# Second half of the shared expert moved behind the routed-expert pipeline, with its PSUM bank guards and the output tail re-ordered

A Trainium2 kernel in raw Bass, reviewed for correctness before it was run.

## The reference

~~~python
import numpy as np
import jax
import jax.numpy as jnp
def _softmax(x, axis=-1):
    return jax.nn.softmax(x, axis=axis)
def _gelu(x):
    return jax.nn.gelu(x, approximate=True)
def _silu(x):
    return jax.nn.silu(x)
def _sigmoid(x):
    return jax.nn.sigmoid(x)
def _layernorm(x, axis=-1, eps=1e-05):
    m = jnp.mean(x, axis=axis, keepdims=True)
    v = jnp.var(x, axis=axis, keepdims=True)
    return (x - m) / jnp.sqrt(v + eps)
def _scatter_add(tgt, idx, src, axis=0):
    return tgt.at[idx].add(src)
def _segment_sum(src, seg, n):
    return jax.ops.segment_sum(src, seg, n)
kernel_name = 'mk_xattn_ffn_d1_seqx_r8_160c64'
def setup_inputs(seed: int=0):
    np.random.seed(seed)
    _w = jnp.asarray
    def _rec_inputs():
        import jax
        import jax.numpy as jnp
        _rk = jax.random.key(seed)
        x = 7.22e-05 + 1 * jax.random.normal(jax.random.fold_in(_rk, 1), (4, 256, 256), jnp.float32)
        _lenS = 256 - jax.random.randint(jax.random.fold_in(_rk, 7), (4,), 0, max(1, 256 // 4) + 1, jnp.int32)
        _lenS2 = 256 - jax.random.randint(jax.random.fold_in(_rk, 8), (4,), 0, max(1, 256 // 4) + 1, jnp.int32)
        _ctx_1024P = jax.random.normal(jax.random.fold_in(_rk, 11), (4, 16, 128), jnp.float32)
        _ctx_1024c = jax.random.dirichlet(jax.random.fold_in(_rk, 511), 0.3 * jnp.ones((16,), jnp.float32), (4, 256))
        _ctx_1024t = jnp.einsum('bsk,bkd->bsd', _ctx_1024c, _ctx_1024P)
        _ctx_1024t = _ctx_1024t * jax.lax.rsqrt(jnp.mean(jnp.square(_ctx_1024t)) + 1e-12) * 0.953939
        ctx_1024 = 2.81802e-05 + 1.00001 * (_ctx_1024t + 0.3 * jax.random.normal(jax.random.fold_in(_rk, 611), (4, 256, 128), jnp.float32))
        return (x, ctx_1024)
    x, ctx_1024 = _rec_inputs()
    def _L0_xattn_setup():
        import jax, jax.numpy as jnp
        import numpy as np
        key = jax.random.key(seed)
        ks = jax.random.split(key, 6)
        B, L, N, C, D = (8, 64, 256, 128, 128)
        return {'teacher_logits': jax.random.normal(ks[0], (B, L, N), dtype=jnp.float32), 'teacher_features': jax.random.normal(ks[1], (B, N, C), dtype=jnp.float32), 'Wq': jax.random.normal(ks[2], (D, C), dtype=jnp.float32) * (1.0 / np.sqrt(C)), 'bq': jnp.zeros((D,), dtype=jnp.float32), 'Wk': jax.random.normal(ks[3], (D, C), dtype=jnp.float32) * (1.0 / np.sqrt(C)), 'bk': jnp.zeros((D,), dtype=jnp.float32)}
    _L0_xattn_all = _L0_xattn_setup()
    _L0_xattn_in = {k: v for k, v in _L0_xattn_all.items() if k in ('Wq', 'bq', 'Wk', 'bk')}
    del _L0_xattn_all
    def _L0_ffn_setup():
        import jax, jax.numpy as jnp
        import numpy as np
        N_EXPERTS = 8
        TOP_K = 2
        C = 256
        H = 128
        HS = 256
        B, T = (1, 64)
        SCALE = 0.02
        key = jax.random.key(seed)
        ks = jax.random.split(key, 10)
        x = jax.random.normal(ks[0], (B, T, C), dtype=jnp.float32)
        gate_w = jax.random.normal(ks[1], (N_EXPERTS, C), dtype=jnp.float32) * SCALE
        w_gate = jax.random.normal(ks[2], (N_EXPERTS, H, C), dtype=jnp.float32) * SCALE
        w_up = jax.random.normal(ks[3], (N_EXPERTS, H, C), dtype=jnp.float32) * SCALE
        w_down = jax.random.normal(ks[4], (N_EXPERTS, C, H), dtype=jnp.float32) * SCALE
        sh_gate = jax.random.normal(ks[5], (HS, C), dtype=jnp.float32) * SCALE
        sh_up = jax.random.normal(ks[6], (HS, C), dtype=jnp.float32) * SCALE
        sh_down = jax.random.normal(ks[7], (C, HS), dtype=jnp.float32) * SCALE
        se_gate_w = jax.random.normal(ks[8], (1, C), dtype=jnp.float32) * SCALE
        return {'x': x, 'gate_w': gate_w, 'w_gate': w_gate, 'w_up': w_up, 'w_down': w_down, 'sh_gate': sh_gate, 'sh_up': sh_up, 'sh_down': sh_down, 'se_gate_w': se_gate_w}
    _L0_ffn_all = _L0_ffn_setup()
    _L0_ffn_in = {k: v for k, v in _L0_ffn_all.items() if k in ('gate_w', 'w_gate', 'w_up', 'w_down', 'sh_gate', 'sh_up', 'sh_down', 'se_gate_w')}
    del _L0_ffn_all
    return {'x': x, 'ctx_1024': ctx_1024, 'L0_xattn_Wq': _L0_xattn_in['Wq'], 'L0_xattn_bq': _L0_xattn_in['bq'], 'L0_xattn_Wk': _L0_xattn_in['Wk'], 'L0_xattn_bk': _L0_xattn_in['bk'], 'L0_ffn_gate_w': _L0_ffn_in['gate_w'], 'L0_ffn_w_gate': _L0_ffn_in['w_gate'], 'L0_ffn_w_up': _L0_ffn_in['w_up'], 'L0_ffn_w_down': _L0_ffn_in['w_down'], 'L0_ffn_sh_gate': _L0_ffn_in['sh_gate'], 'L0_ffn_sh_up': _L0_ffn_in['sh_up'], 'L0_ffn_sh_down': _L0_ffn_in['sh_down'], 'L0_ffn_se_gate_w': _L0_ffn_in['se_gate_w']}
def reference(x, ctx_1024, L0_xattn_Wq, L0_xattn_bq, L0_xattn_Wk, L0_xattn_bk, L0_ffn_gate_w, L0_ffn_w_gate, L0_ffn_w_up, L0_ffn_w_down, L0_ffn_sh_gate, L0_ffn_sh_up, L0_ffn_sh_down, L0_ffn_se_gate_w):
    import jax
    import jax.numpy as jnp
    def _L0_xattn_ref(teacher_logits, teacher_features, Wq, bq, Wk, bk):
        import jax, jax.numpy as jnp
        import numpy as np
        query = jnp.einsum('bnc,dc->bnd', teacher_features, Wq) + bq
        key = jnp.einsum('bnc,dc->bnd', teacher_features, Wk) + bk
        energy = jnp.einsum('bnd,bmd->bnm', query, key)
        attention = jax.nn.softmax(energy, axis=-1)
        x_m = jnp.einsum('bln,bmn->blm', teacher_logits, attention)
        return x_m
    def _L0_ffn_ref(x, gate_w, w_gate, w_up, w_down, sh_gate, sh_up, sh_down, se_gate_w):
        import jax, jax.numpy as jnp
        import numpy as np
        N_EXPERTS = 8
        TOP_K = 2
        C = 256
        H = 128
        HS = 256
        B, T = (1, 64)
        SCALE = 0.02
        Bb, Tt, Cc = x.shape
        xf = x.reshape(-1, Cc)
        scores = xf @ gate_w.T
        ew, ei = jax.lax.top_k(scores, TOP_K)
        ew = jax.nn.softmax(ew, axis=-1)
        x1 = jax.nn.silu(jnp.einsum('td,ehd->teh', xf, w_gate))
        x3 = jnp.einsum('td,ehd->teh', xf, w_up)
        expert_out = jnp.einsum('teh,edh->ted', x1 * x3, w_down)
        onehot = jax.nn.one_hot(ei, N_EXPERTS, dtype=ew.dtype)
        comb = jnp.einsum('ta,tae->te', ew, onehot)
        routed = jnp.einsum('te,ted->td', comb, expert_out)
        shared = jax.nn.silu(xf @ sh_gate.T) * (xf @ sh_up.T) @ sh_down.T
        sgate = jax.nn.sigmoid(xf @ se_gate_w.T)
        return (routed + sgate * shared).reshape(Bb, Tt, Cc)
    x = x + _L0_xattn_ref(_layernorm(x, axis=-1), ctx_1024, L0_xattn_Wq, L0_xattn_bq, L0_xattn_Wk, L0_xattn_bk)
    x = x + _L0_ffn_ref(_layernorm(x, axis=-1), L0_ffn_gate_w, L0_ffn_w_gate, L0_ffn_w_up, L0_ffn_w_down, L0_ffn_sh_gate, L0_ffn_sh_up, L0_ffn_sh_down, L0_ffn_se_gate_w)
    return x
_drawn_inputs = setup_inputs
def setup_inputs(seed=0):
    import zlib
    import numpy as np
    out = dict(_drawn_inputs(seed))
    spreads = {'L0_xattn_bq': (0.0, 0.1), 'L0_xattn_bk': (0.0, 0.8)}
    factors = {'L0_ffn_gate_w': 8.0,
     'L0_ffn_w_gate': 8.0,
     'L0_ffn_w_up': 8.0,
     'L0_ffn_w_down': 8.0,
     'L0_ffn_sh_gate': 8.0,
     'L0_ffn_sh_up': 8.0,
     'L0_ffn_sh_down': 8.0,
     'L0_ffn_se_gate_w': 8.0}
    for name, (base, spread) in spreads.items():
        noise = np.random.default_rng([zlib.crc32(name.encode()), seed]).standard_normal(out[name].shape)
        drawn = base * np.exp(spread * noise) if base else spread * noise
        out[name] = jnp.asarray(drawn.astype(out[name].dtype))
    for name, factor in factors.items():
        out[name] = (out[name] * factor).astype(out[name].dtype)
    return out
~~~

## The kernel before

This version passed the check below.

Parts that the change does not touch are left out, as marked.

~~~python
from contextlib import ExitStack
import numpy as np
import concourse.bass as bass
from concourse import mybir
P = 128
B = 4
L = 256
D = 128
E = 8
LT = L // P
KT = L // P
NT = B * LT
HB = 2
N = HB * L
HALVES = B // HB
SH = 2
UNITS = E + SH
R = E + 2
WU = 3 * L
EPS = 1e-5
WARM = 7
STAGES = 5
EROWS = B * L + P
ROW = L + 8
BLOCKS = 2 * B * L // P + E - 1
PAIRS = (BLOCKS + 1) // 2
JB = 2 * PAIRS
NXG = 6
NY = 3
PLACES = 2 * B * L
RSQRT_SEED = float(0x5F1FFFF9)
RSQRT_STEPS = 9
RSQRT_A, RSQRT_B = 0.703952253, 2.38924456
# ... lines 34 to 38 left out
ALU = mybir.AluOpType
ACT = mybir.ActivationFunctionType
AX = mybir.AxisListType
def xattn_moe_kernel(nc, proj, x, router, ffn, slots_dram, routed_dram, out):
    with ExitStack() as ctx:
        def sb(name, shape, dt=F32):
            return ctx.enter_context(nc.sbuf_tensor(name, shape, dt))
        def sem(name):
            return ctx.enter_context(nc.semaphore(name))
        bank = [ctx.enter_context(nc.psum_tensor(f"bank{i}", [P, 512], F32)) for i in range(8)]
# ... lines 49 to 118 left out
        place = sb("place", [P, JB], I32)
        sh_hi = sb("sh_hi", [P, SH, N], F32R)
        sh_lo = sb("sh_lo", [P, SH, N], F32R)
        xg = sb("xg", [P, NXG, ROW])
        xg_hi = sb("xg_hi", [P, 2, KT, 2, P], F32R)
# ... lines 124 to 149 left out
        sh_gate_ready, sh_up_ready = sem("sh_gate_ready"), sem("sh_up_ready")
        sh_silu_ready, sh_act_ready = sem("sh_silu_ready"), sem("sh_act_ready")
        sh_hi_ready, sh_lo_ready = sem("sh_hi_ready"), sem("sh_lo_ready")
        sh_out_ready, base_ready = sem("sh_out_ready"), sem("base_ready")
        xgT_ready, xg_hi_ready, xg_lo_ready = sem("xgT_ready"), sem("xg_hi_ready"), sem("xg_lo_ready")
        gu_ready, r_silu_ready, r_act_ready = sem("gu_ready"), sem("r_silu_ready"), sem("r_act_ready")
        actT_ready, r_hi_ready, r_lo_ready = sem("actT_ready"), sem("r_hi_ready"), sem("r_lo_ready")
        y_ready, y_stored, place_ready = sem("y_ready"), sem("y_stored"), sem("place_ready")
        y_sent = [sem(f"y_sent{i}") for i in range(NY)]
        out_ready, out_stored = sem("out_ready"), sem("out_stored")
# ... lines 160 to 168 left out
        CTX = [(0, L), (L, N), (N, B * L)]
        UNIT_ORDER = [E, E + 1] + list(range(E))
        SPLIT_AT = {u: i for i, u in enumerate(UNIT_ORDER)}
        Q_PS = [bank[0][:, 0:L], bank[1][:, 0:L], bank[2][:, :]]
        K_PS = [bank[0][:, L:N], bank[1][:, L:N], bank[3][:, :]]
        XT_BANK = [bank[6], bank[7], bank[0], bank[7]]
        E_BANK = [bank[4], bank[5], bank[1], bank[2]]
        PT_BANK = [bank[6], bank[3], bank[0], bank[7]]
        XM_BANK = [bank[4], bank[5], bank[1], bank[2]]
        XNT_BANK = [bank[6], bank[3], bank[0], bank[7]]
        SCORE_BANK, PREFIX_BANK = bank[4], bank[5]
        SH_GATE = [[bank[6], bank[1]], [bank[0], bank[1]]]
        SH_UP = [[bank[3], bank[2]], [bank[7], bank[2]]]
        SH_OUT = [[bank[6], bank[3]], [bank[0], bank[7]]]
        XG_BANK = [bank[6], bank[3]]
        GU_BANK = [bank[1], bank[2]]
        ACTT_BANK = [bank[4], bank[5]]
        Y_BANK = [bank[0], bank[7]]
# ... lines 187 to 198 left out
        def _(sp):
# ... lines 200 to 223 left out
            for i in range(NY):
                mine = [p for p in range(PAIRS) if p % NY == i]
                sp.wait_ge(y_sent[i], 16 * sum(blocks_in(p) for p in mine))
            for i in range(NT):
# ... lines 228 to 234 left out
        def _(pool):
# ... lines 236 to 258 left out
            def send_y(j):
                p, k = j // 2, j % 2
                pool.wait_ge(y_stored, p + 1)
                pool.wait_ge(place_ready, p + 1)
                pool.indirect_dma_start(
# ... lines 264 to 267 left out
            pool.wait_ge(zeros_ready, 1)
            pool.affine_select(out=ident[:], in_=zeros[:, 0:P], compare_op=ALU.not_equal, fill=1.0, base=0,
                               pattern=[[-1, P]], channel_multiplier=1).then_inc(ident_ready, 1)
            pool.iota(iota8[:], pattern=[[0, 2 * LT], [1, E]], base=0, channel_multiplier=0,
                      allow_small_or_imprecise_dtypes=True)
            pool.affine_select(out=before[:], in_=zeros[:, 0:P], compare_op=ALU.is_ge, fill=1.0, base=0,
                               pattern=[[-1, P]], channel_multiplier=1)
            pool.iota(tally[:, 0, LT, :], pattern=[[EROWS // P, E]], base=0, channel_multiplier=0,
                      allow_small_or_imprecise_dtypes=True)
            pool.iota(no_region[:], pattern=[[-(EROWS // P), E]], base=0, channel_multiplier=0,
                      allow_small_or_imprecise_dtypes=True)
            pool.iota(block_no[:], pattern=[[1, JB]], base=0, channel_multiplier=0,
                      allow_small_or_imprecise_dtypes=True)
            pool.iota(block_row[:], pattern=[[P, JB]], base=0, channel_multiplier=0,
                      allow_small_or_imprecise_dtypes=True)
            pool.iota(lane[:], pattern=[[0, 1]], base=0, channel_multiplier=1,
                      allow_small_or_imprecise_dtypes=True)
            then(pool.memset(rows[:, :, :, L:ROW], 0.0))
            pool.iota(rows[:, :, :, L].bitcast(I32), pattern=[[2 * P, NT], [1, 2]], base=0,
                      channel_multiplier=2).then_inc(const_ready, 1)
            pool.wait_ge(router_in, 16)
# ... lines 289 to 308 left out
        def _(act):
# ... lines 310 to 347 left out
            def routing_tanh(h):
                act.wait_ge(margin_ready, (h + 1) * HB)
                half = slice(h * HB * LT, (h + 1) * HB * LT)
                act.activation(tanh_sb[:, half], margin[:, half], ACT.Tanh, scale=0.5).then_inc(tanh_ready, 1)
            def shared_silu(h, u):
                act.wait_ge(sh_gate_ready, h * SH + u + 1)
                act.activation(sh_silu[:, u, :], SH_GATE[h][u][:, :], ACT.Silu).then_inc(sh_silu_ready, 1)
            def shared_hi(h, u):
                act.wait_ge(sh_act_ready, h * SH + u + 1)
                if h:
                    act.wait_ge(sh_out_ready, h)
                act.copy(sh_hi[:, u, :], sh_act[:, u, :]).then_inc(sh_hi_ready, 1)
            def gathered_hi(p):
                act.wait_ge(xgT_ready, p + 1)
                if p >= 2:
                    act.wait_ge(gu_ready, p - 1)
                n = blocks_in(p)
                act.copy(xg_hi[:, p % 2, :, 0:n, :], XG_BANK[p % 2][:, :].rearrange(
                    "p (k b n) -> p k b n", k=KT, b=2)[:, :, 0:n, :]).then_inc(xg_hi_ready, 1)
            def routed_silu(p):
                act.wait_ge(gu_ready, p + 1)
                if p >= 2:
                    act.wait_ge(r_act_ready, p - 1)
                n = blocks_in(p)
                act.activation(r_silu[:, p % 2, 0:n, :], tiles(GU_BANK[p % 2])[:, 0:n, 0:P],
                               ACT.Silu).then_inc(r_silu_ready, 1)
            def routed_hi(p):
                act.wait_ge(actT_ready, p + 1)
                if p >= 2:
                    act.wait_ge(y_ready, p - 1)
                n = blocks_in(p)
                act.copy(r_hi[:, p % 2, 0:n, :], ACTT_BANK[p % 2][:, 0:n * P].rearrange(
                    "p (b n) -> p b n", b=n)).then_inc(r_hi_ready, 1)
            def store_y(p):
                act.wait_ge(y_ready, p + 1)
                if p >= NY:
                    mine = [q for q in range(p) if q % NY == p % NY]
                    act.wait_ge(y_sent[p % NY], 16 * sum(blocks_in(q) for q in mine))
                n = blocks_in(p)
                act.copy(y_sb[:, p % NY, 0:n, :], tiles(Y_BANK[p % 2])[:, 0:n, :]).then_inc(y_stored, 1)
            act.wait_ge(warm_ready, 1)
            load_table(ACT.Exp)
            store_qk(0)
            store_xT(0)
            store_qk(1)
            exps(0)
            store_xT(1)
            store_qk(2)
            exps(1)
            split_hi(0)
            store_xT(2)
            store_probT(0)
            store_xT(3)
            exps(2)
            store_probT(1)
            exps(3)
            split_hi(1)
            store_probT(2)
            load_table(ACT.Silu)
            split_hi(2)
            store_xnT_hi(0)
            store_probT(3)
            store_xnT_hi(1)
            second_rows(0)
            second_rows(1)
            split_hi(3)
            split_hi(4)
            store_xnT_hi(2)
            second_rows(2)
            shared_silu(0, 0)
            store_xnT_hi(3)
            second_rows(3)
            shared_hi(0, 0)
            shared_silu(0, 1)
            shared_hi(0, 1)
            routing_tanh(0)
            for i in range(5, UNITS):
                split_hi(i)
            routing_tanh(1)
            for u in range(SH):
                shared_silu(1, u)
            for u in range(SH):
                shared_hi(1, u)
            gathered_hi(0)
            gathered_hi(1)
            for p in range(PAIRS):
                routed_silu(p)
                if p + 2 < PAIRS:
                    gathered_hi(p + 2)
                if p >= 1:
                    store_y(p - 1)
                routed_hi(p)
            store_y(PAIRS - 1)
        @block.vector
        def _(dve):
            steps = [0]
            def then(ins):
                steps[0] += 1
                ins.then_inc(dve_step, 1)
                dve.wait_ge(dve_step, steps[0])
            def rsqrt(m, y, i0, i1):
                n = slice(i0, i1)
                v, s, t = veps[:, n], seed[:, n], yy[:, n]
                then(dve.tensor_scalar(v, m[:, n, 1], EPS, None, ALU.add))
                then(dve.tensor_scalar(s, v.bitcast(I32), 1, None, ALU.logical_shift_right))
                then(dve.tensor_scalar(y[:, n].bitcast(I32), s, -1.0, RSQRT_SEED, ALU.mult, ALU.add))
                for a, c in ((-RSQRT_A, RSQRT_A * RSQRT_B), (-0.5, 1.5)):
                    c = -RSQRT_B if a != -0.5 else c
                    then(dve.scalar_tensor_tensor(t, y[:, n], a, y[:, n], ALU.mult, ALU.mult))
                    then(dve.tensor_tensor(t, t, v, ALU.mult))
                    c = RSQRT_A * RSQRT_B if a != -0.5 else 1.5
                    then(dve.scalar_tensor_tensor(y[:, n], t, c, y[:, n], ALU.add, ALU.mult))
            def moments(src, st, m, b):
                for i in range(b * LT, (b + 1) * LT):
                    last = dve.bn_stats(st[:, i, :], src[:, i, :])
                then(last)
                for i in range(b * LT, (b + 1) * LT):
                    last = dve.bn_aggr(m[:, i, :], st[:, i, :])
                then(last)
            def moments1(b):
                dve.wait_ge(x_in[b], 16)
                moments(x_sb, stats, mv, b)
            def row_max(b):
                dve.wait_ge(energy_ready, b + 1)
                dve.reduce_max(nmax[:, b * LT:(b + 1) * LT], tiles(E_BANK[b]), AX.X,
                               negate=True).then_inc(nmax_ready, 1)
            def normalise(b):
                dve.wait_ge(exp_ready, b + 1)
                then(dve.reciprocal(rsum[:, b * LT:(b + 1) * LT], psums[:, b * LT:(b + 1) * LT]))
                for t in range(LT):
                    i = b * LT + t
                    last = dve.tensor_scalar(pexp[:, b, t, :], pexp[:, b, t, :], rsum[:, i:i + 1], None, ALU.mult)
                last.then_inc(prob_ready, 1)
            def norm1():
                rsqrt(mv, rstd, 0, NT)
                dve.tensor_tensor(shift[:], mv[:, :, 0], rstd[:], ALU.mult).then_inc(shift_ready, 1)
            def add_attention(b):
                dve.wait_ge(xr_ready, b + 1)
                dve.wait_ge(xm_ready, b + 1)
                for t in range(LT):
                    i = b * LT + t
                    last = dve.scalar_tensor_tensor(x1[:, i, :], tiles(XM_BANK[b])[:, t, :], rstd[:, i:i + 1],
                                                    xr[:, i, :], ALU.mult, ALU.add)
                last.then_inc(x1_ready, 1)
            def moments2(b):
                dve.wait_ge(x1_ready, b + 1)
                moments(x1, stats2, mv2, b)
            def norm2(b):
                for i in range(b * LT, (b + 1) * LT):
                    last = dve.tensor_scalar(rows[:, i, 0, 0:L], x1[:, i, :], mv2[:, i, 0:1], rstd2[:, i:i + 1],
                                             ALU.subtract, ALU.mult)
                last.then_inc(xn_ready, 1)
            def store_xnT_lo(b):
                dve.wait_ge(xnT_hi_ready, b + 1)
                cols = slice(b * L, (b + 1) * L)
                dve.tensor_tensor(xnT_lo[:, :, cols], tiles(XNT_BANK[b]), xnT_hi[:, :, cols].bitcast(F32),
                                  ALU.subtract).then_inc(xnT_lo_ready, 1)
            def top_two(b):
                both = slice(b * LT, (b + 1) * LT)
                dve.wait_ge(score_ready, b + 1)
                dve.tensor_reduce(score[:, both], scores_of(b).rearrange("p (t i r) -> p t r i", t=LT, i=2), AX.X,
# ... lines 509 to 563 left out
            def shares(h):
                dve.wait_ge(tanh_ready, h + 1)
                half = slice(h * HB * LT, (h + 1) * HB * LT)
                dve.tensor_scalar(sgate[:, half], tanh_sb[:, half, 1], 0.5, 0.5, ALU.mult, ALU.add)
                dve.tensor_scalar(share0[:, half], tanh_sb[:, half, 0], 0.5, 0.5, ALU.mult, ALU.add)
                then(dve.tensor_scalar(share1[:, half], tanh_sb[:, half, 0], -0.5, 0.5, ALU.mult, ALU.add))
            def shared_act(h, u):
                dve.wait_ge(sh_silu_ready, h * SH + u + 1)
                dve.wait_ge(sh_up_ready, h * SH + u + 1)
                dve.tensor_tensor(sh_act[:, u, :], SH_UP[h][u][:, :], sh_silu[:, u, :],
                                  ALU.mult).then_inc(sh_act_ready, 1)
            def shared_lo(h, u):
                dve.wait_ge(sh_hi_ready, h * SH + u + 1)
                dve.tensor_tensor(sh_lo[:, u, :], sh_act[:, u, :], sh_hi[:, u, :].bitcast(F32),
                                  ALU.subtract).then_inc(sh_lo_ready, 1)
            def base(h):
                dve.wait_ge(sh_out_ready, h + 1)
                for t in range(HB * LT):
                    i = h * HB * LT + t
                    last = dve.scalar_tensor_tensor(x1[:, i, :], tiles(SH_OUT[h][t // 2])[:, t % 2, :],
                                                    sgate[:, i:i + 1], x1[:, i, :], ALU.mult, ALU.add)
                last.then_inc(base_ready, 1)
            def gathered_lo(p):
                dve.wait_ge(xg_hi_ready, p + 1)
# ... lines 588 to 597 left out
            def routed_act(p):
# ... lines 599 to 602 left out
                dve.tensor_tensor(r_act[:, p % 2, 0:n, :], tiles(GU_BANK[p % 2])[:, 0:n, P:2 * P],
                                  r_silu[:, p % 2, 0:n, :], ALU.mult).then_inc(r_act_ready, 1)
            def routed_lo(p):
                dve.wait_ge(r_hi_ready, p + 1)
                n = blocks_in(p)
                dve.tensor_tensor(r_lo[:, p % 2, 0:n, :], ACTT_BANK[p % 2][:, 0:n * P].rearrange(
                    "p (b n) -> p b n", b=n), r_hi[:, p % 2, 0:n, :].bitcast(F32),
                                  ALU.subtract).then_inc(r_lo_ready, 1)
            def finish(i):
                dve.wait_ge(back_in[i], 16)
                then(dve.scalar_tensor_tensor(x1[:, i, :], back[:, i, 0, :], share0[:, i:i + 1], x1[:, i, :],
                                              ALU.mult, ALU.add))
                dve.scalar_tensor_tensor(x1[:, i, :], back[:, i, 1, :], share1[:, i:i + 1], x1[:, i, :],
                                         ALU.mult, ALU.add).then_inc(out_ready, 1)
            dve.memset(unread_in[:], 0.0)
            dve.memset(warm[:], 0.0).then_inc(warm_ready, 1)
            dve.memset(ones[:], 1.0)
            dve.memset(ones8[:], 1.0)
            moments1(0)
            moments1(1)
            row_max(0)
            moments1(2)
            row_max(1)
            moments1(3)
            normalise(0)
            norm1()
            normalise(1)
            row_max(2)
            add_attention(0)
            moments2(0)
            row_max(3)
            add_attention(1)
            moments2(1)
            normalise(2)
            rsqrt(mv2, rstd2, 0, 2 * LT)
            dve.wait_ge(const_ready, 1)
            norm2(0)
            norm2(1)
            normalise(3)
            store_xnT_lo(0)
            add_attention(2)
            moments2(2)
            rsqrt(mv2, rstd2, 2 * LT, 3 * LT)
            norm2(2)
            store_xnT_lo(1)
            top_two(0)
            add_attention(3)
            moments2(3)
            rsqrt(mv2, rstd2, 3 * LT, 4 * LT)
            norm2(3)
            slots(0)
            store_xnT_lo(2)
            top_two(1)
            slots(1)
            shared_act(0, 0)
            shared_lo(0, 0)
            store_xnT_lo(3)
            top_two(2)
            slots(2)
            shared_act(0, 1)
            shared_lo(0, 1)
            top_two(3)
            slots(3)
            block_table()
            shares(0)
            base(0)
            block_ends()
            shares(1)
            shared_act(1, 0)
            shared_act(1, 1)
            shared_lo(1, 0)
            shared_lo(1, 1)
            base(1)
            gathered_lo(0)
            places(0)
            gathered_lo(1)
            places(1)
            for p in range(PAIRS):
                routed_act(p)
                if p + 2 < PAIRS:
                    gathered_lo(p + 2)
                    places(p + 2)
                routed_lo(p)
            for i in range(NT):
                finish(i)
        @block.tensor
        def _(pe):
            def transpose4(dst, src):
                for k in range(KT):
                    for t in range(LT):
                        last = pe.transpose(dst[:, k, t * P:(t + 1) * P], src[:, t, k * P:(k + 1) * P], ident[:])
                return last
            def project(i):
                c0, c1 = CTX[i]
                pe.wait_ge(proj_in[i], 16)
                pe.matmul(Q_PS[i], wqT, ctxT[:, c0:c1], start=True, stop=True).then_inc(qk_ready, 1)
                pe.matmul(K_PS[i], wkT, ctxT[:, c0:c1], start=True, stop=True).then_inc(qk_ready, 1)
            def transpose_x(b):
                pe.wait_ge(x_in[b], 16)
                if b == 3:
                    pe.wait_ge(xT_stored, 2)
                transpose4(tiles(XT_BANK[b]), x_sb[:, b * LT:(b + 1) * LT, :]).then_inc(xT_ready, 1)
            def energy(b):
                pe.wait_ge(q_stored, min(b, 2) + 1)
                pe.wait_ge(k_stored, min(b, 2) + 1)
                for t in range(LT):
                    n = b * L + t * P
                    last = pe.matmul(tiles(E_BANK[b])[:, t, :], qT[:, n:n + P], kT[:, b * L:(b + 1) * L],
                                     start=True, stop=True)
                last.then_inc(energy_ready, 1)
            def transpose_prob(b):
                pe.wait_ge(prob_ready, b + 1)
                pe.wait_ge(xT_stored, (1, 2, 3, 4)[b])
                transpose4(tiles(PT_BANK[b]), pexp[:, b]).then_inc(probT_ready, 1)
            def attend(b):
                pe.wait_ge(xT_stored, b + 1)
                pe.wait_ge(probT_stored, b + 1)
                for t in range(LT):
                    for k in range(KT):
                        last = pe.matmul(tiles(XM_BANK[b])[:, t, :], xT[:, b, k, t * P:(t + 1) * P],
                                         probT[:, b % 2, k, :], start=(k == 0), stop=(k == KT - 1))
                last.then_inc(xm_ready, 1)
            def warm_up(n):
                for _ in range(n):
                    pe.matmul(bank[3][:, :], warm[:, 0:P], warm[:], start=True, stop=True)
            def transpose_xn(b):
                pe.wait_ge(xn_ready, b + 1)
                pe.wait_ge(probT_stored, b + 1)
                transpose4(tiles(XNT_BANK[b]), rows[:, b * LT:(b + 1) * LT, 0, :]).then_inc(xnT_ready, 1)
            def route(b):
                pe.wait_ge(router_split, 1)
                pe.wait_ge(x1_ready, 1)
                pe.wait_ge(xnT_lo_ready, b + 1)
                if b:
                    pe.wait_ge(score_read, b)
                for t in range(LT):
                    cols = slice(b * L + t * P, b * L + (t + 1) * P)
                    parts = [(a, k) for k in range(KT) for a in (xnT_lo, xnT_hi)]
                    for i, (a, k) in enumerate(parts):
                        last = pe.matmul(scores_of(b)[:, t * 2 * R:(t + 1) * 2 * R], a[:, k, cols],
                                         router_parts[:, k].rearrange("p i r -> p (i r)"),
                                         start=(i == 0), stop=(i == len(parts) - 1))
                last.then_inc(score_ready, 1)
            def prefix(b):
                pe.wait_ge(const_ready, 1)
                pe.wait_ge(x1_ready, 2)
                pe.wait_ge(picked_ready, b + 1)
                if b:
                    pe.wait_ge(prefix_read, b)
                i0, i1, end = b * LT, b * LT + 1, (b + 1) * LT
                pe.matmul(prefix_of(i0, end), ones[:], tally[:, b, LT:, :].broadcast_to([P, LT, E]), start=True,
                          stop=False)
                pe.matmul(prefix_of(i1, end), ones[:], tally[:, b, 0, :], start=False, stop=False)
                last = pe.matmul(prefix_of(i0, end), before[:], tally[:, b, 0:LT, :], start=False, stop=True)
                if b == B - 1:
                    pe.matmul(prefix_of(NT, NT + 1), ones[:], no_region[:], start=True, stop=False)
                    for t in range(LT + 1):
                        pe.matmul(prefix_of(NT, NT + 1), ones[:], tally[:, b, t, :], start=False, stop=(t == LT))
                    for t in range(LT + 1):
                        last = pe.matmul(prefix_of(NT + 1, NT + 2), ones[:], tally[:, b, t, :], start=(t == 0),
                                         stop=(t == LT))
                last.then_inc(prefix_ready, 1)
            def shared_hidden(h, u, kind, ps):
                unit = E + u
                for i, (w, a, ready) in enumerate(((ffn_hi, xnT_hi, xnT_hi_ready), (ffn_lo, xnT_hi, xnT_hi_ready),
                                                   (ffn_hi, xnT_lo, xnT_lo_ready))):
                    pe.wait_ge(ready, (h + 1) * HB)
                    for k in range(KT):
                        c = k * L + kind * P
                        last = pe.matmul(ps[:, :], w[:, unit, c:c + P], a[:, k, h * N:(h + 1) * N],
                                         start=(i == 0 and k == 0), stop=(i == 2 and k == KT - 1))
                return last
            def shared_gate(h, u):
                pe.wait_ge(ffn_split, u + 1)
                if h == 0:
                    pe.wait_ge(x1_ready, 2 + u)
                elif u == 1:
                    pe.wait_ge(sh_act_ready, 2)
                shared_hidden(h, u, 0, SH_GATE[h][u]).then_inc(sh_gate_ready, 1)
            def shared_up(h, u):
                if h == 0:
                    pe.wait_ge(x1_ready, 3 + u)
                shared_hidden(h, u, 1, SH_UP[h][u]).then_inc(sh_up_ready, 1)
            def shared_down(h):
                pe.wait_ge(sh_lo_ready, (h + 1) * SH)
                for t in range(HB * LT):
                    for u in range(SH):
                        for a, w in ((sh_hi, ffn_hi), (sh_hi, ffn_lo), (sh_lo, ffn_hi)):
                            last = pe.matmul(tiles(SH_OUT[h][t // 2])[:, t % 2, :], a[:, u, t * P:(t + 1) * P],
                                             w[:, E + u, 2 * L:3 * L], start=(u == 0 and a is sh_hi and w is ffn_hi),
                                             stop=(u == SH - 1 and a is sh_lo))
                last.then_inc(sh_out_ready, 1)
            def gather_T(p):
                if p < 2:
                    pe.wait_ge(base_ready, 1)
                else:
                    pe.wait_ge(xg_lo_ready, p - 1)
                ps = XG_BANK[p % 2][:, :].rearrange("p (k b n) -> p k b n", k=KT, b=2)
                for b in range(blocks_in(p)):
                    j = 2 * p + b
                    pe.wait_ge(xg_in[j % NXG], 16 * (j // NXG + 1))
                    for k in range(KT):
                        last = pe.transpose(ps[:, k, b, :], xg[:, j % NXG, k * P:(k + 1) * P], ident[:])
                last.then_inc(xgT_ready, 1)
            chosen = [None] * JB
            def routed_hidden(p):
                if p < 2:
                    pe.wait_ge(sh_act_ready, 4)
                else:
                    pe.wait_ge(r_act_ready, p - 1)
                pe.wait_ge(xg_lo_ready, p + 1)
                for b in range(blocks_in(p)):
                    j = 2 * p + b
                    chosen[j] = pe.value_load(expert_of[0:1, j:j + 1], min_val=0, max_val=E)
                    u = bass.ds(chosen[j], 1)
                    for i, (w, a) in enumerate(((ffn_hi, xg_hi), (ffn_lo, xg_hi), (ffn_hi, xg_lo))):
                        for k in range(KT):
                            last = pe.matmul(tiles(GU_BANK[p % 2])[:, b, :], a[:, p % 2, k, b, :],
                                             w[:, u, k * L:(k + 1) * L].rearrange("p o n -> p (o n)"),
                                             start=(i == 0 and k == 0), stop=(i == 2 and k == KT - 1))
                last.then_inc(gu_ready, 1)
            def act_T(p):
                pe.wait_ge(r_act_ready, p + 1)
                if p < 2:
                    pe.wait_ge(table_ready, 1)
                else:
                    pe.wait_ge(r_lo_ready, p - 1)
                for b in range(blocks_in(p)):
                    last = pe.transpose(ACTT_BANK[p % 2][:, b * P:(b + 1) * P], r_act[:, p % 2, b, :], ident[:])
                last.then_inc(actT_ready, 1)
            def routed_down(p):
                if p < 2:
                    pe.wait_ge(base_ready, 2)
                else:
                    pe.wait_ge(y_stored, p - 1)
                pe.wait_ge(r_lo_ready, p + 1)
                for b in range(blocks_in(p)):
                    u = bass.ds(chosen[2 * p + b], 1)
                    for i, (a, w) in enumerate(((r_hi, ffn_hi), (r_hi, ffn_lo), (r_lo, ffn_hi))):
                        last = pe.matmul(tiles(Y_BANK[p % 2])[:, b, :], a[:, p % 2, b, :],
                                         w[:, u, 2 * L:3 * L].rearrange("p o n -> p (o n)"), start=(i == 0), stop=(i == 2))
                last.then_inc(y_ready, 1)
            pe.wait_ge(warm_ready, 1)
            warm_up(WARM)
            project(0)
            pe.wait_ge(ident_ready, 1)
            transpose_x(0)
            project(1)
            energy(0)
            transpose_x(1)
            energy(1)
            project(2)
            transpose_x(2)
            energy(2)
            transpose_prob(0)
            attend(0)
            transpose_x(3)
            energy(3)
            transpose_prob(1)
            attend(1)
            transpose_prob(2)
            attend(2)
            transpose_xn(0)
            route(0)
            transpose_prob(3)
            attend(3)
            transpose_xn(1)
            route(1)
            shared_gate(0, 0)
            prefix(0)
            transpose_xn(2)
            shared_up(0, 0)
            prefix(1)
            route(2)
            shared_gate(0, 1)
            transpose_xn(3)
            prefix(2)
            shared_up(0, 1)
            route(3)
            shared_down(0)
            prefix(3)
            for u in range(SH):
                shared_gate(1, u)
                shared_up(1, u)
            shared_down(1)
            pe.wait_ge(table_ready, 1)
            pe.wait_ge(ffn_split, UNITS)
            gather_T(0)
            gather_T(1)
            for p in range(PAIRS):
                routed_hidden(p)
                if p + 2 < PAIRS:
                    gather_T(p + 2)
                if p >= 1:
                    routed_down(p - 1)
                act_T(p)
            routed_down(PAIRS - 1)
def kernel(x, ctx_1024, L0_xattn_Wq, L0_xattn_bq, L0_xattn_Wk, L0_xattn_bk, L0_ffn_gate_w, L0_ffn_w_gate,
           L0_ffn_w_up, L0_ffn_w_down, L0_ffn_sh_gate, L0_ffn_sh_up, L0_ffn_sh_down, L0_ffn_se_gate_w):
    import concourse.bacc as bacc
    from concourse.bass_utils import run_bass_kernel_spmd
    def rows(a):
        return np.asarray(a, dtype=np.float32)
    ctxT = rows(ctx_1024).reshape(B * L, D).T
    proj = np.concatenate([rows(L0_xattn_bq)[:, None], rows(L0_xattn_bk)[:, None], rows(L0_xattn_Wq).T,
                           rows(L0_xattn_Wk).T, ctxT], axis=1)
    router = np.concatenate([rows(L0_ffn_gate_w), rows(L0_ffn_se_gate_w), np.zeros((1, L), np.float32)], axis=0)
    router = router.T.reshape(KT, P, R).transpose(1, 0, 2)
    def hidden_blocks(experts, shared):
        w = np.concatenate([rows(experts), rows(shared).reshape(SH, P, L)], axis=0)
        return w.reshape(UNITS, P, KT, P).transpose(0, 3, 2, 1)
    gate = hidden_blocks(L0_ffn_w_gate, L0_ffn_sh_gate)
    up = hidden_blocks(L0_ffn_w_up, L0_ffn_sh_up)
    hidden = np.stack([gate, up], axis=3).reshape(UNITS, P, KT * 2 * P)
    down = np.concatenate([rows(L0_ffn_w_down), rows(L0_ffn_sh_down).reshape(L, SH, P).transpose(1, 0, 2)], axis=0)
    ffn = np.concatenate([hidden, down.transpose(0, 2, 1)], axis=2)
    nc = bacc.Bacc("TRN2", target_bir_lowering=False, num_devices=1)
    arrays = {"proj": proj, "x": rows(x).reshape(NT, P, L), "router": router, "ffn": ffn}
    arrays = {name: np.ascontiguousarray(a) for name, a in arrays.items()}
    args = [nc.dram_tensor(name, a.shape, F32, kind="ExternalInput").ap() for name, a in arrays.items()]
    out = nc.dram_tensor("out", (NT, P, L), F32, kind="ExternalOutput").ap()
    slots_dram = nc.dram_tensor("slots_dram", ((E + 1) * EROWS, ROW), F32, kind="Internal").ap()
    routed_dram = nc.dram_tensor("routed_dram", (PLACES, L), F32, kind="Internal").ap()
    xattn_moe_kernel(nc, *args, slots_dram, routed_dram, out)
    result = run_bass_kernel_spmd(nc, [arrays], core_ids=[0]).results[0]["out"]
    return np.ascontiguousarray(result.reshape(B, L, L))
~~~

## The change

The shared expert's work for the second half of the tokens no longer stands in front of the routed blocks. It runs after the last routed pair, where it can fill the time spent sending routed rows to DRAM and reading them back. The guards on the shared PSUM banks are adjusted: the routed stages wait only for the first half, and the late shared matmuls wait for the last routed reads. On the vector engine the final accumulations of the first four row tiles are interleaved with the late shared steps, and the other four follow `base(1)`.

~~~diff
--- before.py
+++ after.py
@@ -423,12 +423,8 @@
             routing_tanh(0)
             for i in range(5, UNITS):
                 split_hi(i)
             routing_tanh(1)
-            for u in range(SH):
-                shared_silu(1, u)
-            for u in range(SH):
-                shared_hi(1, u)
             gathered_hi(0)
             gathered_hi(1)
             for p in range(PAIRS):
                 routed_silu(p)
@@ -437,8 +433,12 @@
                 if p >= 1:
                     store_y(p - 1)
                 routed_hi(p)
             store_y(PAIRS - 1)
+            for u in range(SH):
+                shared_silu(1, u)
+            for u in range(SH):
+                shared_hi(1, u)
         @block.vector
         def _(dve):
             steps = [0]
             def then(ins):
@@ -667,13 +667,8 @@
             shares(0)
             base(0)
             block_ends()
             shares(1)
-            shared_act(1, 0)
-            shared_act(1, 1)
-            shared_lo(1, 0)
-            shared_lo(1, 1)
-            base(1)
             gathered_lo(0)
             places(0)
             gathered_lo(1)
             places(1)
@@ -682,9 +677,18 @@
                 if p + 2 < PAIRS:
                     gathered_lo(p + 2)
                     places(p + 2)
                 routed_lo(p)
-            for i in range(NT):
+            for u in range(SH):
+                shared_act(1, u)
+            for i in range(LT):
+                finish(i)
+            for u in range(SH):
+                shared_lo(1, u)
+            for i in range(LT, HB * LT):
+                finish(i)
+            base(1)
+            for i in range(HB * LT, NT):
                 finish(i)
         @block.tensor
         def _(pe):
             def transpose4(dst, src):
@@ -775,10 +779,11 @@
             def shared_gate(h, u):
                 pe.wait_ge(ffn_split, u + 1)
                 if h == 0:
                     pe.wait_ge(x1_ready, 2 + u)
-                elif u == 1:
-                    pe.wait_ge(sh_act_ready, 2)
+                else:
+                    pe.wait_ge(r_act_ready, PAIRS)
+                    pe.wait_ge(y_stored, PAIRS)
                 shared_hidden(h, u, 0, SH_GATE[h][u]).then_inc(sh_gate_ready, 1)
             def shared_up(h, u):
                 if h == 0:
                     pe.wait_ge(x1_ready, 3 + u)
@@ -806,9 +811,9 @@
                 last.then_inc(xgT_ready, 1)
             chosen = [None] * JB
             def routed_hidden(p):
                 if p < 2:
-                    pe.wait_ge(sh_act_ready, 4)
+                    pe.wait_ge(sh_act_ready, 2)
                 else:
                     pe.wait_ge(r_act_ready, p - 1)
                 pe.wait_ge(xg_lo_ready, p + 1)
                 for b in range(blocks_in(p)):
@@ -831,9 +836,9 @@
                     last = pe.transpose(ACTT_BANK[p % 2][:, b * P:(b + 1) * P], r_act[:, p % 2, b, :], ident[:])
                 last.then_inc(actT_ready, 1)
             def routed_down(p):
                 if p < 2:
-                    pe.wait_ge(base_ready, 2)
+                    pe.wait_ge(base_ready, 1)
                 else:
                     pe.wait_ge(y_stored, p - 1)
                 pe.wait_ge(r_lo_ready, p + 1)
                 for b in range(blocks_in(p)):
@@ -880,12 +885,8 @@
             shared_up(0, 1)
             route(3)
             shared_down(0)
             prefix(3)
-            for u in range(SH):
-                shared_gate(1, u)
-                shared_up(1, u)
-            shared_down(1)
             pe.wait_ge(table_ready, 1)
             pe.wait_ge(ffn_split, UNITS)
             gather_T(0)
             gather_T(1)
@@ -896,8 +897,12 @@
                 if p >= 1:
                     routed_down(p - 1)
                 act_T(p)
             routed_down(PAIRS - 1)
+            for u in range(SH):
+                shared_gate(1, u)
+                shared_up(1, u)
+            shared_down(1)
 def kernel(x, ctx_1024, L0_xattn_Wq, L0_xattn_bq, L0_xattn_Wk, L0_xattn_bk, L0_ffn_gate_w, L0_ffn_w_gate,
            L0_ffn_w_up, L0_ffn_w_down, L0_ffn_sh_gate, L0_ffn_sh_up, L0_ffn_sh_down, L0_ffn_se_gate_w):
     import concourse.bacc as bacc
     from concourse.bass_utils import run_bass_kernel_spmd
~~~

## The check

The check is the build for the chip, then a run in the instruction-level simulator with its race detector on. The run must end, and the outputs must be finite and agree with the reference within bounds. The ways it can end:

A. it passes
B. a data race: two accesses to the same memory (SBUF, PSUM or DRAM) that nothing orders, a PSUM bank conflict among them
C. a semaphore race: a wait that different increments can meet, or an increment or clear that is not ordered with a wait and can change what the wait sees
D. deadlock or hang: instructions wait on each other for ever, whether the build finds the cycle, the simulator stops, or the run times out
E. NaN or inf turns up in an output or on the way
F. wrong values: finite, but they differ from the reference by more than the check allows
G. a read of memory that was never written or still holds another tile's data, or an access out of bounds
H. the build refuses the kernel: no space, an operand or instruction that the hardware rules do not allow, or a check of the builder such as low-precision accumulation
I. the chip stops the program with an error

## The review, before the run

Sizes: BLOCKS = 23, PAIRS = 12, NT = 8, HB*LT = 4.

**PSUM banks**
- GU banks 1 and 2, first use: `pe.wait_ge(sh_act_ready, 2)` follows `shared_act(0, 1)`. That step reads bank 2 and itself waits for `shared_silu(0, 1)`, which reads bank 1. Safe.
- Y banks 0 and 7, first use: they last held `XNT_BANK[2]` and `XNT_BANK[3]`. `base_ready` 1 comes from DVE after `store_xnT_lo(3)`, which waited for the ACT copies. Safe.
- Late gate and up in banks 0, 7, 1, 2: `y_stored >= 12` covers the Y reads. `r_act_ready >= 12` covers the GU reads on DVE, and on ACT through the silu that each product consumes. Safe.
- `shared_down(1)` overwrites banks 0 and 7. `sh_lo_ready >= 4` implies `sh_hi_ready` 4, hence both silus, and also `shared_act(1, 0)`. Safe.

**Counts and cycles**
- `y_stored` and `r_act_ready` each reach exactly 12 before ACT or DVE enters the late shared work.
- `sh_gate_ready`, `sh_silu_ready`, `sh_act_ready`, `sh_hi_ready` and `sh_lo_ready` each reach 4 in order.
- `finish(0)` and `finish(1)` stand before `shared_lo(1, u)`. `back_in` needs `y_sent`, which needs only `y_stored` and `place_ready`. No cycle found.
- `out_ready` still rises in order i = 0..7.

**SBUF reuse**
- `sh_silu`: ACT waited on `sh_act_ready` 1 and 2 in the first half.
- `sh_hi`: guarded by `sh_out_ready`. `sh_lo`: guarded through `sh_hi_ready`.
- `shared_lo(1, u)` reads `sh_act`, written by the same engine. The route through ACT (`sh_act_ready`, then `sh_hi_ready`) orders it.
- `back`, `xnT_hi` and `xnT_lo` are declared in omitted lines. An alias there cannot be excluded, but nothing suggests one.

**The place of least trust: `base(1)` into `finish(4)`**
- `base(1)` issues four `scalar_tensor_tensor` instructions that write `x1[:, 4..7, :]`. Only the last signals: `last.then_inc(base_ready, 1)`. DVE never waits for `base_ready`.
- The next DVE code is `finish(4)`: `dve.wait_ge(back_in[i], 16)`, then an instruction that reads and rewrites `x1[:, 4, :]`.
- `back_in[4]` comes from a load gated by `y_sent`. It can already be 16 before `base(1)` starts, so it says nothing about that write. The `then` inside `finish` waits after the first instruction, too late to protect its read.
- Previously the pair loop lay between `base(1)` and the first `finish`, and PE's wait on `base_ready` 2 fed back to DVE. Both the distance and that feedback are gone.
- The rest of the kernel orders such pairs explicitly. `moments2` starts with `dve.wait_ge(x1_ready, b + 1)` on DVE's own increment, `moments` uses `then(last)`, and `shares` ends in `then`.
- The Trainium skill's "VectorE: DVE Perf Modes" page says the pipeline drain does not make a same-engine read-after-write safe. It also says one intervening DVE instruction removed the measured staleness. Three stand between here, so the values may well be right, but no semaphore orders the pair for the race detector.
- `finish(5)` to `finish(7)` are covered by the `then` in `finish(4)`. `finish(0)` to `finish(3)` use `base(0)`, which many later waits cover.
- A `dve.wait_ge(base_ready, 2)` after `base(1)`, or ending it in a `then`-style wait, would close the gap.

**Numerics:** the order of additions into `x1` per tile is unchanged: shared term, then the two routed terms. Operands and dtypes are the same.

The remaining doubt is whether the detector accepts program order on one engine. The kernel's consistent self-waits suggest it does not.

Chances: A 20, B 72, C 1, D 3, E 0.5, F 2, G 0.5, H 0.5, I 0.5

Forecast: B

## The result

The version failed with a data race.

~~~text
RaceCondition: Single-core race (core 0)
READ(x1) without proper synchronization with prior op WRITE(x1) which is DVE instruction #261, but this READ is only synchronized with DVE instructions through #259.
Prior Instruction I-1530 : DVE TensorScalarPtr wait:S[sh_out_ready]>=2 out=[dt.float32@x1_set+1024:[[2048, 128], [1, 256]]] in=[dt.float32@bank0_set:[[512, 128], [1, 256]], dt.float32@sgate_set+4:[[8, 128], [1, 1]], dt.float32@x1_set+1024:[[2048, 128], [1, 256]]] op0=AluOpType.mult reverse0=False op1=AluOpType.add reverse1=False apply_transpose=False is_tensor_scalar_addr=False is_scalar_tensor_tensor=True is_tensor_tensor_scan=False negate_second_output=False 
Current Instruction I-1535 : DVE TensorScalarPtr wait:S[back_in4]>=16 out=[dt.float32@x1_set+1024:[[2048, 128], [1, 256]]] in=[dt.float32@rows_set+2112:[[4224, 128], [1, 256]], dt.float32@share0_set+4:[[8, 128], [1, 1]], dt.float32@x1_set+1024:[[2048, 128], [1, 256]]] op0=AluOpType.mult reverse0=False op1=AluOpType.add reverse1=False apply_transpose=False is_tensor_scalar_addr=False is_scalar_tensor_tensor=True is_tensor_tensor_scan=False negate_second_output=False  update:S[dve_step]++1
~~~

## The repair

A later version passed the same check. Against the failing version:

~~~diff
--- before.py
+++ after.py
@@ -681,18 +681,19 @@
             for u in range(SH):
                 shared_act(1, u)
             for i in range(LT):
                 finish(i)
             for u in range(SH):
                 shared_lo(1, u)
             for i in range(LT, HB * LT):
                 finish(i)
             base(1)
+            dve.wait_ge(base_ready, 2)
             for i in range(HB * LT, NT):
                 finish(i)
         @block.tensor
         def _(pe):
             def transpose4(dst, src):
                 for k in range(KT):
                     for t in range(LT):
                         last = pe.transpose(dst[:, k, t * P:(t + 1) * P], src[:, t, k * P:(k + 1) * P], ident[:])
                 return last
~~~

## Why

**The two instructions**

The prior instruction in the message writes `x1_set+1024`, reads `bank0_set`, and waits for `sh_out_ready` at 2. The second index of `x1` steps 256 elements, so offset 1024 is `x1[:, 4, :]`. `SH_OUT[1][0]` is `bank[0]`. This is the first trip (t = 0, i = 4) of `base(1)`.

The current instruction waits for `back_in4`, reads `share0_set+4`, and reads and writes the same `x1` range. It is the first instruction of `finish(4)`, which now directly follows `base(1)` on DVE.

**Why nothing orders them**

`base(1)` issues four instructions, for i = 4 to 7. Only the last one signals: `last.then_inc(base_ready, 1)`. After the change DVE does not wait for that increment, and no printed line waits for `base_ready` at 2.

`finish(4)` begins with `dve.wait_ge(back_in[i], 16)`. The routed rows no longer depend on `base(1)`, so that wait carries no news of its write. The `then` in `finish(4)` waits after its instruction has been issued, too late for that instruction's own read.

The numbers in the message fit this order. The last self-wait before `base(1)` is the `then` on the first instruction of `finish(3)`. If waits are not counted, that instruction is #259, the second of `finish(3)` is #260, and the first of `base(1)` is #261. The message says the read is synchronised only through #259.

**How the earlier version was ordered**

`base(1)` stood before the pair loop, and `routed_down(0)` began with `pe.wait_ge(base_ready, 2)`. PE runs `routed_down(0)` in trip p = 1, before `act_T(1)`. From there `actT_ready` 2 led to `r_hi_ready` 2, which DVE's `routed_lo(1)` waits for. DVE therefore learned, through PE and ACT, that `base(1)` had completed. `finish(0)` to `finish(3)`, each with a `then` self-wait, also stood between `base(1)` and `finish(4)`. The path of the routed rows out through `y_ready`, `y_stored` and `y_sent` depended on the same wait.

The change moved `base(1)` behind the loop and lowered that wait to `pe.wait_ge(base_ready, 1)`. The lower value is needed: with 2, PE would wait in `routed_down(0)` for `base(1)`, which now stands behind DVE's pair loop and itself needs later PE work. Moving `base(1)` removed an ordering that `finish` had received without stating it.

**The repair**

The repair is one line, `dve.wait_ge(base_ready, 2)`, after `base(1)`. `base_ready` is incremented once by `base(0)` and once by `base(1)`. The second increment is attached to the fourth instruction of `base(1)`, so reaching 2 means the whole of `base(1)` has completed before `finish(4)` reads.

This is a cure: it supplies the missing completion wait and hides nothing. Nothing else was changed, so the re-cut `finish` loops, the PE guards and the ACT order all passed as they stood in the failing version.

Only `finish(4)` was exposed by this pair. Its `then` also covers the earlier writes that `finish(5)` to `finish(7)` read.

**What stays open**

The failing run stopped at the detector, so it does not show whether its output values would have been right.

## On a chip

The evidence does not settle whether a chip would compute wrong values here. The Trainium skill's "VectorE: DVE Perf Modes" page reports stale same-engine reads between consecutive instructions with no semaphore, but also says that one intervening DVE instruction removed them, and by the code three instructions of `base(1)` stand between this write and this read. The semaphore order is missing, while actual harm is unproven and, on that measurement, unlikely.

## The review in hindsight

The review forecast the right letter and named the exact pair, `base(1)` into `finish(4)`. The deciding step was to ask what `back_in[4]` proves: it "says nothing about that write". With that it noticed that "The `then` inside `finish` waits after the first instruction, too late to protect its read."

It also saw a lost feedback through PE that had ordered the pair before, and it proposed the line that the repair adds. It took the kernel's own self-waits, as in `moments2` and `shares`, as the sign that program order on one engine would not satisfy the detector, and the message confirms that. No real flaw shows in the argument. The review could have traced the old feedback to the wait where it reached DVE, `r_hi_ready` 2 in `routed_lo(1)`, to make the loss concrete.

## What to carry to other kernels

When a stage is moved to sit directly before its consumer on the same engine, look for a semaphore wait between the write and the read; program order alone did not satisfy the race detector here. Before lowering or moving a wait, follow its chain through the other engines and list every pair it ordered, including pairs whose two ends lie on one engine. A completion increment orders a later instruction only if that instruction comes, directly or through other engines' waits, after a wait for that value or a higher one, and a wait placed after the reading instruction cannot protect its read.
